# A change to a kernel

A Trainium2 kernel in raw Bass. Each change is traced through the code before it is run; then its result is given, and at the end why.

## The inputs

The reference program's inputs, by name, type and shape:

~~~text
L0_attn_x: float32 [2, 1024, 512]
L0_attn_w_q: float32 [512, 512]
L0_attn_w_k: float32 [512, 512]
L0_attn_w_v: float32 [512, 512]
L0_attn_w_o: float32 [512, 512]
L0_ffn_weight: float32 [512, 512]
L0_ffn_bias: float32 [512]
L0_ffn_ln_gamma: float32 [512]
L0_ffn_ln_beta: float32 [512]
~~~

## The kernel

This version passes the check below. Parts that the changes do not touch are left out, as marked.

~~~python
from contextlib import ExitStack
import concourse.bass as bass
from concourse import mybir
F32 = mybir.dt.float32
F16 = mybir.dt.float16
ALU = mybir.AluOpType
ACT = mybir.ActivationFunctionType
AX = mybir.AxisListType
BATCH, T, C, HEADS = 2, 1024, 512, 16
D = C // HEADS
P = 128
TILES = T // P
CC = C // P
HALF = 512
BLOCKS = T // HALF
GH = P // D
GROUPS = HEADS // GH
SETS = 3
LN_EPS = 1e-5
Q_EPS = 1e-5
W_SCALE = 64.0
QK_SCALE = 16.0
CTX_SCALE = 16.0
EXP_SCALE = float(D) ** -0.5 / (QK_SCALE * QK_SCALE)
MAX_SCALE = 2048.0
MASK_ROW = 3 * D
MAX_ROW = MASK_ROW + TILES
ROWS_A = MAX_ROW
ROWS_B = MAX_ROW + 2
STEPS = 48
ALL = BATCH * GROUPS
A_START, B_START = 6, 18
SUM_LAG, PV_LAG = 5, 7
P_PLACES = 4
A_ORDER = [(i, half) for i in range(TILES) for half in range(i // 4 + 1)]
A_UNITS = len(A_ORDER)
B_ORDER = [(half, j) for half in range(BLOCKS) for j in range(4 * half + 4)]
B_END = STEPS * (ALL + 1) + B_START + STEPS
LAST_STEP = B_END + PV_LAG + 6
O0_START = STEPS * ALL
O1_START = B_END - 20
CTX_STEPS = [B_START + STEPS * (g + 3) + 10 for g in range(GROUPS)]
def macaron(nc, x, w_q, w_k, w_v, w_o, w_f, bias, gamma, beta, cos_t, sin_t, ident_in, ident16_in,
            q_rows, k_rows, spread, out):
    ctx = ExitStack()
    with ctx:
        def sb(name, shape, dt):
            return ctx.enter_context(nc.sbuf_tensor(name, shape, dt))
        def sem(name):
            return ctx.enter_context(nc.semaphore(name))
        def each(name):
            return [sem(f"{name}{b}") for b in range(BATCH)]
        def dram(name, shape, dt):
            return nc.dram_tensor(name, shape, dt, kind="Internal").ap()
# ... lines 55 to 62 left out
        cos_s = sb("cos_s", [P, T], F32)
        sin_s = sb("sin_s", [P, T], F32)
        qst = sb("qst", [P, SETS, GH, T], F16)
        kst = sb("kst", [P, SETS, GH, T], F16)
        rhl = sb("rhl", [P, 2, 2, HALF], F16)
        t1 = sb("t1", [P, 2, HALF], F32)
# ... lines 69 to 72 left out
        ident16 = sb("ident16", [P, P], F16)
# ... lines 74 to 77 left out
        rot = sb("rot", [P, 2, HALF], F32)
# ... lines 79 to 84 left out
        rmax = sb("rmax", [P, HEADS * A_UNITS], F32)
        mparts = sb("mparts", [P, 2, 2, TILES], F16)
        mrows = sb("mrows", [2 * TILES, 2, P], F16)
        hold = sb("hold", [P, 12], F32)
        def flat(tile, n):
            part = tile[:, :, :] if n is None else tile[:, n, :, :]
            return part.rearrange("p h t -> p (h t)").bitcast(F32).rearrange("p (a b) -> p a b", a=4)
# ... lines 92 to 106 left out
        bank = [ctx.enter_context(nc.psum_tensor(f"bank{i}", [P, HALF], F32)) for i in range(8)]
        pa = bank[0:3]
# ... lines 109 to 111 left out
        pp = bank[7]
# ... lines 113 to 120 left out
        s_tables = sem("s_tables")
# ... lines 122 to 135 left out
        s_rstd = sem("s_rstd")
# ... lines 137 to 152 left out
        s_ffn3 = each("s_ffn3_")
        s_up3 = each("s_up3_")
        s_proj = sem("s_proj")
        s_rot = sem("s_rot")
        s_spread = [sem(f"s_spread{i}") for i in range(2)]
        s_rope = sem("s_rope")
        s_rh = sem("s_rh")
        s_rl = sem("s_rl")
        s_stack = [sem(f"s_stack{i}") for i in range(4)]
        s_qa = sem("s_qa")
        s_max = sem("s_max")
        s_mp = sem("s_mp")
        s_mtr = sem("s_mtr")
        s_mrows = sem("s_mrows")
# ... lines 167 to 175 left out
        s_cl = sem("s_cl")
        s_o = each("s_o")
        s_oup = each("s_oup")
# ... lines 179 to 185 left out
        block = ctx.enter_context(nc.Block())
        def proj_unit(k, lag=0):
            g, r = divmod(k - lag, STEPS)
            if 0 <= g < ALL and r % A_UNITS < 6:
                return g, r // A_UNITS, r % A_UNITS
        def proj_after(k, lag):
            u = proj_unit(k, lag)
            return u[:2] if u and u[2] == 5 else None
        def v_unit(k, lag=0):
            n, i = divmod(k - lag, 6)
            if 0 <= n < BATCH * TILES:
                return n // TILES, n % TILES, i
        def o_unit(k, lag=0):
            r, i = divmod(k - lag - O0_START, 12)
            if 0 <= r < TILES and i < 6:
                return 0, r, i
        def o_late(k, lag=0):
            r, i = divmod(k - lag - O1_START, 6)
            if 0 <= r < 4:
                return 1, r, i
        def a_unit(k):
            g, r = divmod(k - A_START, STEPS)
            if 1 <= g <= ALL:
                return g - 1, r // A_UNITS, *A_ORDER[r % A_UNITS]
        def max_head(k, lag):
            t = a_unit(k - lag)
            return t[:2] if t and t[2:] == A_ORDER[-1] else None
        def b_unit(k):
            g, r = divmod(k - B_START, STEPS)
            if 2 <= g < ALL + 2:
                half, j = B_ORDER[r // GH]
                q0 = max(half * HALF, j * P)
                return g - 2, r // GH, r % GH, half, j, q0, (half + 1) * HALF - q0
        def pv_step(k, lag):
            t = b_unit(k - lag)
            return (t[0], t[1], *t[3:]) if t and t[2] == 0 else None
        def ctx_half(k, lag=1):
            s = pv_step(k - lag, PV_LAG)
            return (s[0], s[2]) if s and s[3] == 4 * s[2] + 3 else None
# ... lines 225 to 228 left out
        X_STEP = [32 + n for n in range(4)] + [44 + n for n in range(4)]
        S3_STEP = [O0_START + 43, O0_START + 91]
        N3_STEP = [O0_START + 47, O0_START + 95]
        Y3_STEP = [O0_START + 55 + 2 * n for n in range(4)] + [O0_START + 97 + 2 * n for n in range(4)]
        F3_STEP = [O0_START + 65 + 4 * r for r in range(4)] + [O0_START + 107 + 4 * r for r in range(4)]
        def product_part(starts, k):
            for r, at in enumerate(starts):
                if at <= k < at + 3:
                    return r, k - at
        @block.sync
        def _(sp):
            def load_x(b, bl):
                sp.dma_start(rows[b][:, 4 * bl:4 * bl + 4, :],
                             x[b, bl * HALF:(bl + 1) * HALF, :].rearrange("(t p) c -> p t c", p=P)).then_inc(s_x[bl][b], 16)
            def load_w(i, w):
                sp.dma_start(stage[i], w.rearrange("(a p) o -> p a o", p=P)).then_inc(s_w[i], 16)
            def mask_rows(first_set, last_set):
                for stack, first, last, const in ((qst, MASK_ROW, MAX_ROW, q_rows), (kst, MASK_ROW, ROWS_B, k_rows)):
                    sp.dma_start(stack[first:last, first_set:last_set, :, :].rearrange("r s h t -> r (s h) t"),
                                 const.rearrange("r (a t) -> r a t", a=1).broadcast_to(
                                     [last - first, (last_set - first_set) * GH, T])).then_inc(s_rows[min(first_set, 1)], 16)
            def residual_out(b, bl):
                sp.wait_ge(s_up1[b], 4 * bl + 4)
                sp.dma_start(x1_dram[b][:, 4 * bl:4 * bl + 4, :], rows[b][:, 4 * bl:4 * bl + 4, :]).then_inc(s_x1out[bl][b], 16)
            def columns_out(bl):
                cols = slice(bl * HALF, (bl + 1) * HALF)
                sp.wait_ge(s_xl[1], 4 * bl + 4)
                sp.dma_start(xh_dram[:, :, cols], ch[:, :, cols]).then_inc(s_xout, 16)
                sp.dma_start(xl_dram[:, :, cols], cl[:, :, cols]).then_inc(s_xout, 16)
            def columns_in(bl):
                cols = slice(bl * HALF, (bl + 1) * HALF)
                sp.wait_ge(s_xout, 64)
                sp.wait_ge(s_proj, 4 * 3 + 2 * bl + 2)
                sp.dma_start(xh[:, :, cols], xh_dram[:, :, cols]).then_inc(s_xin[bl], 16)
                sp.dma_start(xl[:, :, cols], xl_dram[:, :, cols]).then_inc(s_xin[bl], 16)
            def context_out(g):
                sp.wait_ge(s_cl, 2 * g + 2)
                sp.dma_start(ch_dram[:, g, :], ch[:, g, :]).then_inc(s_cout[g], 16)
                sp.dma_start(cl_dram[:, g, :], cl[:, g, :]).then_inc(s_cout[g], 16)
            def context_in(bl):
                cols = slice(bl * HALF, (bl + 1) * HALF)
                for g in range(GROUPS):
                    sp.wait_ge(s_cout[g], 32)
                sp.wait_ge(s_proj, 4 * 7 + 2 * bl + 2)
                sp.dma_start(xh[:, :, cols], ch_dram[:, :, cols]).then_inc(s_cin[bl], 16)
                sp.dma_start(xl[:, :, cols], cl_dram[:, :, cols]).then_inc(s_cin[bl], 16)
            def store(b, r):
                sp.wait_ge(s_up3[b], r + 1)
                sp.dma_start(out[b, r * P:(r + 1) * P, :], resid[b][r // 4][:, r % 4, :]).then_inc(s_out, 16)
# ... lines 278 to 284 left out
            load_w(2, w_v)
            sp.dma_start(cos_s[:, :], cos_t).then_inc(s_tables, 16)
            sp.dma_start(sin_s[:, :], sin_t).then_inc(s_tables, 16)
            load_w(3, w_o)
            sp.wait_ge(s_wl, 2)
            mask_rows(0, 1)
            residual_out(0, 0)
            residual_out(0, 1)
            for k in range(LAST_STEP):
                if u := proj_after(k, 8):
                    g, m = u
                    n = 4 * g + m
                    sp.wait_ge(s_rl, n + 1)
                    if n >= 2:
                        g2, m2 = divmod(n - 2, 4)
                        sp.wait_ge(s_stack[m2], (g2 + 1) * 16)
                    low, again = (slice(0, 3, 2), 1) if m % 2 else (slice(0, 2), 2)
                    sp.dma_start(spread[n % 2, low].rearrange("a p t -> p a t"), rhl[:, n % 2, :, :]
                                 ).then_inc(s_spread[n % 2], 16)
                    sp.dma_start(spread[n % 2, again], rhl[:, n % 2, 0, :]).then_inc(s_spread[n % 2], 16)
                if u := proj_after(k, 11):
                    g, m = u
                    n = 4 * g + m
                    dst, cols = (kst if m % 2 else qst), slice(m // 2 * HALF, (m // 2 + 1) * HALF)
                    sp.wait_ge(s_spread[n % 2], (n // 2 + 1) * 32)
                    if g >= SETS:
                        sp.wait_ge(s_qb, STEPS * (g - SETS + 1))
                    sp.dma_start(dst[0:MASK_ROW, g % SETS, :, cols],
                                 spread[n % 2].rearrange("a (d h) t -> (a d) h t", h=GH)).then_inc(s_stack[m], 16)
                if e := max_head(k, 7):
                    g, h = e
                    n = GH * g + h
                    sp.wait_ge(s_mrows, n + 1)
                    sp.dma_start(qst[MAX_ROW:ROWS_B, g % SETS, h, :], mrows[:, n % 2, :]).then_inc(s_mdma[h], 16)
                for bl in range(BLOCKS):
                    if k == F1_STEP[4 * bl + 3] + 6:
                        residual_out(1, bl)
                    if k == X_STEP[4 * bl + 3] + 4:
                        columns_out(bl)
                    if k == STEPS * 3 + 20 + 24 * bl:
                        columns_in(bl)
                    if k == STEPS * 7 + 20 + 24 * bl:
                        context_in(bl)
                if k == X_STEP[7] + 4:
                    sp.wait_ge(s_wl, 4)
# ... lines 330 to 338 left out
                if k == B_END - STEPS + 4:
                    sp.wait_ge(s_qb, STEPS * 7)
                    for bl in range(BLOCKS):
                        sp.wait_ge(s_x1out[bl][1], 16)
# ... lines 343 to 352 left out
        def _(pool):
# ... lines 354 to 358 left out
            def rstd_of(b, bl, i):
                cols = slice(4 * bl, 4 * bl + 4)
                pool.wait_ge(s_var, i)
                pool.tensor_tensor(rstd[:, b, cols], var_e[:, b, cols], half_neg[:, :], ALU.pow).then_inc(s_rstd, 1)
            rstd_of(0, 0, 1)
            rstd_of(0, 1, 2)
            pool.wait_ge(s_bias, 32)
            pool.wait_ge(s_rstd, 2)
            pool.tensor_scalar(bias_rows[0:1, :], cf[0:1, :], -1.0, None, ALU.mult).then_inc(s_brow, 1)
            pool.wait_ge(s_brow, 1)
            pool.tensor_scalar(cf[32:33, :], cf[32:33, :], -1.0, None, ALU.mult).then_inc(s_brow, 1)
            pool.wait_ge(s_brow, 2)
            pool.tensor_copy(bias_rows[32:33, :], cf[32:33, :]).then_inc(s_brow, 1)
            pool.wait_ge(s_brow, 3)
            pool.tensor_tensor(bias_rows[32:33, :], cf[32:33, :], bias_rows[32:33, :], ALU.subtract).then_inc(s_brow, 1)
            pool.wait_ge(s_brow, 4)
            rstd_of(1, 0, 3)
            rstd_of(0, 0, 4)
            rstd_of(1, 1, 5)
            rstd_of(0, 1, 6)
            for k in range(LAST_STEP):
                for bl in range(BLOCKS):
                    if k == S2_STEP[bl] + 1:
                        rstd_of(1, bl, 7 + bl)
                    if k == S3_STEP[bl] + 1:
                        rstd_of(0, bl, 9 + bl)
                if u := proj_after(k, 3):
                    n = 4 * u[0] + u[1]
                    pool.wait_ge(s_rot, n + 1)
                    pool.tensor_tensor(t1[:, n % 2, :], t1[:, n % 2, :], rot[:, n % 2, :], ALU.add).then_inc(s_rope, 1)
                if u := proj_after(k, 7):
                    n = 4 * u[0] + u[1]
                    pool.wait_ge(s_rh, n + 1)
                    pool.tensor_tensor(rhl[:, n % 2, 1, :], t1[:, n % 2, :], rhl[:, n % 2, 0, :], ALU.subtract
                                       ).then_inc(s_rl, 1)
                if c := ctx_half(k, 5):
                    g, half = c
                    cols = slice(half * HALF, (half + 1) * HALF)
                    pool.wait_ge(s_ch, 2 * g + half + 1)
                    if g == 0:
                        pool.wait_ge(s_xout, 64)
                    if g >= GROUPS:
                        pool.wait_ge(s_cout[g - GROUPS], 32)
                    pool.tensor_tensor(cl[:, g % GROUPS, cols], cf[:, :], ch[:, g % GROUPS, cols], ALU.subtract).then_inc(s_cl, 1)
            rstd_of(1, 0, 11)
            rstd_of(1, 1, 12)
            pool.wait_ge(s_rstd, 12)
        @block.scalar
        def _(act):
            nc.scalar.preload_act_table_set("natural_log_exp_and_others")
            act.dma_start(ident[:, :], ident_in).then_inc(s_const, 16)
            act.dma_start(gam[:, :], gamma).then_inc(s_const, 16)
            act.dma_start(bet[:, :], beta).then_inc(s_const, 16)
            act.dma_start(ident16[:, :], ident16_in).then_inc(s_const, 16)
            act.dma_start(cf[0:1, :], bias).then_inc(s_bias, 16)
            act.dma_start(cf[32:33, :], bias).then_inc(s_bias, 16)
            def weight_high(i):
                act.wait_ge(s_w[i], 16)
                nc.scalar.activation(wh[:, i, :, :], stage[i], ACT.Copy, scale=W_SCALE).then_inc(s_wh, 1)
            def scale_shift(src, f_high, f_full, done):
                nc.scalar.activation(f_high, src[:, :], ACT.Identity, bias=bet[:, cc:cc + 1], scale=gam[:, cc:cc + 1])
                nc.scalar.activation(f_full, src[:, :], ACT.Identity, bias=bet[:, cc:cc + 1], scale=gam[:, cc:cc + 1]
                                     ).then_inc(done, 1)
            def columns1(b, n):
                nonlocal cc
                bl, cc = divmod(n, CC)
                act.wait_ge(s_ytr1[b], n + 1)
                if b:
                    act.wait_ge(s_fl1[0], n + 1)
                scale_shift(y1_bank[b][n], col_h[b][:, cc, bl * HALF:(bl + 1) * HALF], f1[b][bl][:, cc, :], s_f1[b])
            def columns3(b, n):
                nonlocal cc
                bl, cc = divmod(n, CC)
                act.wait_ge(s_ytr3[b], n + 1)
                if b:
                    act.wait_ge(s_ffn3[0], 4 * bl + 4)
                    act.wait_ge(s_pv, 12 * ALL)
                elif bl:
                    act.wait_ge(s_fl3[0], n - 3)
                scale_shift(y3_bank[b][n], xh[:, cc, bl * HALF:(bl + 1) * HALF], f3[b][bl][:, cc, :], s_f3[b])
            def x_high(b, n):
                bl, c2 = divmod(n, CC)
                act.wait_ge(s_xtr[b], n + 1)
                nc.scalar.activation(col_h[b][:, c2, bl * HALF:(bl + 1) * HALF], x_bank[b][n][:, :], ACT.Copy).then_inc(s_xh[b], 1)
# ... lines 443 to 452 left out
            for k in range(LAST_STEP):
# ... lines 454 to 463 left out
                if (v := v_unit(k, 1)) and v[2] == 5:
                    b, r, i = v
                    act.wait_ge(s_v[b], r + 1)
                    act.wait_ge(s_x1out[r // 4][b], 16)
                    nc.scalar.activation(rows[b][:, r, :], pv[r % 2][:, :], ACT.Copy, scale=1.0 / W_SCALE).then_inc(s_vs[b], 1)
                if t := b_unit(k):
                    g, st, h, half, j, q0, n = t
                    u = STEPS * g + GH * st + h
                    act.wait_ge(s_qb, u + 1)
                    if 12 * g + st >= P_PLACES:
                        act.wait_ge(s_pv, 12 * g + st + 1 - P_PLACES)
                    nc.scalar.activation(probs[:, st % P_PLACES, h, 0:n], pb[u % 2][:, 0:n], ACT.Exp,
                                         scale=EXP_SCALE).then_inc(s_eb, 1)
                if e := max_head(k, 6):
                    n = GH * e[0] + e[1]
                    act.wait_ge(s_mtr, n + 1)
                    if n >= 2:
                        g2, h2 = divmod(n - 2, GH)
                        act.wait_ge(s_mdma[h2], (g2 + 1) * 16)
                    nc.scalar.activation(mrows[:, n % 2, :], pp[0:2 * TILES, 0:P // 2].bitcast(F16), ACT.Copy).then_inc(s_mrows, 1)
                if u := proj_after(k, 6):
                    n = 4 * u[0] + u[1]
                    act.wait_ge(s_rope, n + 1)
                    if n >= 2:
                        act.wait_ge(s_spread[n % 2], (n // 2) * 32)
                    nc.scalar.activation(rhl[:, n % 2, 0, :], t1[:, n % 2, :], ACT.Copy).then_inc(s_rh, 1)
                if c := ctx_half(k, 0):
                    n = 2 * c[0] + c[1]
                    act.wait_ge(s_sum, 12 * c[0] + 4 + 8 * c[1])
                    if n:
                        act.wait_ge(s_cl, n)
                    nc.scalar.activation(cf[:, :], psum[:, :], ACT.Ln).then_inc(s_ln, 1)
                    act.wait_ge(s_ln, n + 1)
                    nc.scalar.activation(cf[:, :], cf[:, :], ACT.Exp, scale=-1.0).then_inc(s_rec, 1)
                if c := ctx_half(k, 4):
# ... lines 499 to 508 left out
        def _(dve):
            links = [0]
            def link(ins):
                links[0] += 1
                ins.then_inc(s_link, 1)
                dve.wait_ge(s_link, links[0])
            def statistics(b, bl, n, mul, add, src):
                for r in range(4):
                    last = nc.vector.bn_stats(stats[:, 4 * bl + r, :], src[:, r, :])
                    last = last.then_inc(s_link, 1)
                    links[0] += 1
                dve.wait_ge(s_link, links[0])
                nc.vector.memset(hold[:, n - 1:n], 0.0)
                for r in range(4 * bl, 4 * bl + 4):
                    nc.vector.bn_aggr(mv[:, b, r, :], stats[:, r, :]).then_inc(s_aggr, 1)
                dve.wait_ge(s_aggr, 4 * n)
                cols = slice(4 * bl, 4 * bl + 4)
                nc.vector.tensor_scalar(var_e[:, b, cols], mv[:, b, cols, 1], mul, add, ALU.mult, ALU.add).then_inc(s_var, 1)
            def normalize(b, bl, n, src, dst, done):
                dve.wait_ge(s_rstd, n)
                for r in range(4):
                    at = 4 * bl + r
                    nc.vector.tensor_scalar(dst[:, r, :], src[:, r, :], mv[:, b, at, 0:1], rstd[:, b, at:at + 1],
                                            ALU.subtract, ALU.mult).then_inc(done, 1)
            def f_low(n, f_full, f_high, f_lo, ready, done):
                bl, cc = divmod(n, CC)
                cols = slice(bl * HALF, (bl + 1) * HALF)
                dve.wait_ge(ready, n + 1)
                nc.vector.tensor_tensor(f_lo[:, cc, cols], f_full[bl][:, cc, :], f_high[:, cc, cols], ALU.subtract
                                        ).then_inc(done, 1)
            def ffn_update(r, banks, res, ready, done):
                dve.wait_ge(ready, r + 1)
                nc.vector.scalar_tensor_tensor(res[r // 4][:, r % 4, :], banks[r][:, :], -0.5, res[r // 4][:, r % 4, :],
                                               ALU.mult, ALU.add).then_inc(done, 1)
            def x_low(b, n):
                bl, cc = divmod(n, CC)
                dve.wait_ge(s_xh[b], n + 1)
                cols = slice(bl * HALF, (bl + 1) * HALF)
                nc.vector.tensor_tensor(col_l[b][:, cc, cols], x_bank[b][n][:, :], col_h[b][:, cc, cols], ALU.subtract
                                        ).then_inc(s_xl[b], 1)
            def attention_update(b, r):
                dve.wait_ge(s_o[b], r + 1)
                dve.wait_ge(s_x1in[b], 32)
                at = resid[b][r // 4][:, r % 4, :]
                nc.vector.scalar_tensor_tensor(at, o_bank[b][r][:, :], 1.0 / (CTX_SCALE * W_SCALE), at, ALU.mult, ALU.add
                                               ).then_inc(s_oup[b], 1)
            def weight_scale():
                dve.wait_ge(s_w[4], 16)
                nc.vector.tensor_reduce(sums[:, 0:1], wf_s, AX.XY, ALU.add, apply_absolute_value=True).then_inc(s_abs, 1)
            def ternary():
                dve.wait_ge(s_tot, 1)
                nc.vector.tensor_scalar(sums[:, 1:2], pp[:, 0:1], 1.0 / (C * C), Q_EPS, ALU.mult, ALU.add).then_inc(s_abs, 1)
                dve.wait_ge(s_abs, 2)
                nc.vector.tensor_scalar(sums[:, 2:3], sums[:, 1:2], 0.5, None, ALU.mult).then_inc(s_abs, 1)
                nc.vector.tensor_scalar(sums[:, 3:4], sums[:, 1:2], -0.5, None, ALU.mult).then_inc(s_abs, 1)
                dve.wait_ge(s_abs, 4)
                nc.vector.tensor_scalar(wtg, wf_s, sums[:, 2:3], None, ALU.is_gt).then_inc(s_abs, 1)
                dve.wait_ge(s_abs, 5)
                nc.vector.scalar_tensor_tensor(wt[:, :, :], wf_s, sums[:, 3:4], wtg, ALU.is_lt, ALU.subtract).then_inc(s_tern, 1)
            def weight_low(i, cc):
                dve.wait_ge(s_wh, i + 1)
                last = nc.vector.scalar_tensor_tensor(wl[:, i, cc, :], stage[i][:, cc, :], W_SCALE, wh[:, i, cc, :],
                                                      ALU.mult, ALU.subtract)
                if cc == CC - 1:
                    last.then_inc(s_wl, 1)
            TWICE = (1 + LN_EPS, LN_EPS * LN_EPS)
            ONCE = (1.0, LN_EPS)
# ... lines 576 to 608 left out
            for k in range(LAST_STEP):
# ... lines 610 to 625 left out
                for bl in range(BLOCKS):
# ... lines 627 to 632 left out
                    if k == S3_STEP[bl]:
                        dve.wait_ge(s_oup[0], 4 * bl + 4)
                        statistics(0, bl, 9 + bl, *TWICE, resid[0][bl])
                    if k == N3_STEP[bl]:
# ... lines 637 to 639 left out
                if t := a_unit(k):
                    g, h, i, half = t
                    u = k - A_START - STEPS
                    at = A_UNITS * (GH * (g % GROUPS) + h) + i + 4 * half
                    dve.wait_ge(s_qa, u + 1)
                    n = min(HALF, (i + 1) * P - half * HALF)
                    nc.vector.tensor_reduce(rmax[:, at:at + 1], pa[u % 3][:, 0:n], AX.X, ALU.max,
                                            negate=True).then_inc(s_max, 1)
                if u := proj_after(k, 1):
                    n = 4 * u[0] + u[1]
                    cols = slice(u[1] // 2 * HALF, (u[1] // 2 + 1) * HALF)
                    dve.wait_ge(s_proj, n + 1)
                    if n == 0:
                        dve.wait_ge(s_tables, 32)
                    if n >= 2:
                        dve.wait_ge(s_rl, n - 1)
                    nc.vector.tensor_tensor(t1[:, n % 2, :], pp[:, :], cos_s[:, cols], ALU.mult)
                for lag, first in ((1, 0), (2, P // 2)):
                    if u := proj_after(k, lag):
                        n, other = 4 * u[0] + u[1], P // 2 - first
                        cols = slice(u[1] // 2 * HALF, (u[1] // 2 + 1) * HALF)
                        last = nc.vector.tensor_tensor(rot[first:first + P // 2, n % 2, :], pp[other:other + P // 2, :],
                                                       sin_s[other:other + P // 2, cols], ALU.mult)
                        if first:
                            last.then_inc(s_rot, 1)
                if (o := o_unit(k, 1) or o_late(k, 1)) and o[2] == 5:
                    attention_update(o[0], o[1])
                if e := max_head(k, 1):
                    n = GH * e[0] + e[1]
                    s, at = n % 2, A_UNITS * (n % HEADS)
                    dve.wait_ge(s_max, A_UNITS * (n + 1))
                    if n >= 2:
                        dve.wait_ge(s_mtr, n - 1)
                    link(nc.vector.tensor_tensor(rmax[:, at + 4:at + 8], rmax[:, at + 4:at + 8],
                                                 rmax[:, at + 8:at + 12], ALU.min))
                    link(nc.vector.tensor_scalar(mparts[:, s, 0, :], rmax[:, at:at + 8], 1.0 / MAX_SCALE, None, ALU.mult))
                    nc.vector.scalar_tensor_tensor(mparts[:, s, 1, :], rmax[:, at:at + 8], 1.0 / MAX_SCALE,
                                                   mparts[:, s, 0, :], ALU.mult, ALU.subtract).then_inc(s_mp, 1)
                if c := ctx_half(k, 2):
                    n = 2 * c[0] + c[1]
# ... lines 680 to 701 left out
        def _(pe):
# ... lines 703 to 706 left out
            def transposed(dst, src, cc, done):
                for r in range(4):
                    last = nc.tensor.transpose(dst[:, r * P:(r + 1) * P], src[:, r, cc * P:(cc + 1) * P], ident[:, :])
                last.then_inc(done, 1)
            def product(dst, r, high, low, parts, done):
                for n in parts:
                    if n == 0:
                        last = nc.tensor.matmul(dst[:, :], ones16[:, :], bias_rows[:, :], start=True, stop=False)
                    else:
                        a, cc = divmod(n - 1, CC)
                        last = nc.tensor.matmul(dst[:, :], (high, low)[a][:, cc, r * P:(r + 1) * P], wt[:, cc, :],
                                                start=False, stop=(n == 2 * CC))
                if parts[-1] == 2 * CC:
                    last.then_inc(done, 1)
            def output_products(b, r, ns):
                high, low = ((xh, xl), (ch, cl))[b]
                for n in ns:
                    a, g = divmod(n, GROUPS)
                    last = nc.tensor.matmul(o_bank[b][r][:, :], (high, low)[PASSES[a][0]][:, g, r * P:(r + 1) * P],
                                            (wh, wl)[PASSES[a][1]][:, 3, g, :], start=(n == 0), stop=(n == 3 * GROUPS - 1))
                if ns[-1] == 3 * GROUPS - 1:
                    last.then_inc(s_o[b], 1)
            PASSES = [(0, 0), (1, 0), (0, 1)]
            THIRDS = [(0, 1, 2), (3, 4, 5), (6, 7, 8)]
# ... lines 731 to 743 left out
                transposed(x_bank[0][cc], y1[0][0], cc, s_xtr[0])
            xp, wp = (xh, xl), (wh, wl)
            evacuated = 0
            moved = 0
            for k in range(LAST_STEP):
                if k == 1:
                    pe.wait_ge(s_y2[0], 8)
                    for cc in range(CC):
                        transposed(x_bank[0][4 + cc], y1[0][1], cc, s_xtr[0])
                if t := b_unit(k):
# ... lines 754 to 758 left out
                        pe.wait_ge(s_eb, u - 1)
                    nc.tensor.matmul(pb[u % 2][:, 0:n], kst[0:ROWS_B, g % SETS, h, j * P:(j + 1) * P],
                                     qst[0:ROWS_B, g % SETS, h, q0:q0 + n], start=True, stop=True).then_inc(s_qb, 1)
                if t := a_unit(k):
                    g, h, i, half = t
                    u = k - A_START - STEPS
                    if h == 0:
                        for m in range(2 + 2 * (i // 4)):
                            pe.wait_ge(s_stack[m], (g + 1) * 16)
                        if g < 2:
                            pe.wait_ge(s_rows[g], 32)
                            pe.wait_ge(s_xl[1], 8)
                    if u >= 3:
                        pe.wait_ge(s_max, u - 2)
                    n = min(HALF, (i + 1) * P - half * HALF)
                    nc.tensor.matmul(pa[u % 3][:, 0:n], qst[0:ROWS_A, g % SETS, h, i * P:(i + 1) * P],
                                     kst[0:ROWS_A, g % SETS, h, half * HALF:half * HALF + n],
                                     start=True, stop=True).then_inc(s_qa, 1)
                if u := proj_unit(k):
                    g, m, i = u
                    if i == 0:
# ... lines 780 to 782 left out
                        if g == GROUPS:
                            pe.wait_ge(s_xin[m // 2], 32)
                        if evacuated:
                            pe.wait_ge(s_rot, evacuated)
                        if moved:
                            pe.wait_ge(s_mrows, moved)
                    og = g % GROUPS
                    for n in (2 * i, 2 * i + 1):
                        a, cc = divmod(n, CC)
                        xw, ww = PASSES[a]
                        last = nc.tensor.matmul(pp[:, :], wp[ww][:, m % 2, cc, og * P:(og + 1) * P],
                                                xp[xw][:, cc, m // 2 * HALF:(m // 2 + 1) * HALF],
                                                start=(n == 0), stop=(n == 3 * CC - 1))
                    if i == 5:
                        last.then_inc(s_proj, 1)
                        evacuated += 1
                if o := o_unit(k):
                    b, r, i = o
                    if i == 0:
                        pe.wait_ge(s_rot, evacuated)
                        pe.wait_ge(s_mrows, moved)
                        pe.wait_ge(s_wl, 4)
                        pe.wait_ge(s_cin[r // 4], 32)
                        if r:
                            pe.wait_ge(s_oup[0], r)
                    output_products(0, r, (2 * i, 2 * i + 1))
                if o := o_late(k):
                    b, r, i = o
                    if i == 0 and r == 0:
                        pe.wait_ge(s_mrows, moved)
                        pe.wait_ge(s_max, STEPS * ALL)
                        pe.wait_ge(s_cl, 2 * ALL - 1)
                        pe.wait_ge(s_oup[0], TILES)
                    if i == 0 and r >= 2:
                        pe.wait_ge(s_oup[1], r - 1)
                    output_products(1, r, (2 * i, 2 * i + 1))
                if v := v_unit(k):
# ... lines 820 to 834 left out
                for n in range(8):
# ... lines 836 to 848 left out
                    if k == Y3_STEP[n]:
                        pe.wait_ge(s_y3[0], 4 * (n // 4) + 4)
                        pe.wait_ge(s_max, STEPS * ALL)
                        if n in (2, 3, 6, 7):
                            pe.wait_ge(s_f3[0], n - 1)
                        elif n >= 4:
                            pe.wait_ge(s_up3[0], n - 1)
# ... lines 856 to 868 left out
                        if r % 4 >= 2:
                            pe.wait_ge(s_up3[0], r - 1)
                    product(f3_bank[0][r], r, xh, xl, THIRDS[i], s_ffn3[0])
                if e := max_head(k, 5):
                    n = GH * e[0] + e[1]
                    pe.wait_ge(s_rot, evacuated)
                    if k > O0_START:
                        pe.wait_ge(s_oup[0], (k - O0_START - 6) // 12 + 1)
                    pe.wait_ge(s_mp, n + 1)
                    if moved:
                        pe.wait_ge(s_mrows, moved)
                    nc.tensor.transpose(pp[0:2 * TILES, 0:P // 2].bitcast(F16),
                                        mparts[:, n % 2, :, :].rearrange("p a t -> p (a t)"),
                                        ident16[:, :]).then_inc(s_mtr, 1)
                    moved += 1
                if t := pv_step(k, SUM_LAG):
                    g, st, half, j, q0, n = t
                    pe.wait_ge(s_eb, STEPS * g + GH * (st + 1))
                    if st == 0 and g % GROUPS == 0:
                        pe.wait_ge(s_vs[g // GROUPS], TILES)
                    if j == 0 and (g or half):
                        pe.wait_ge(s_ln, 2 * g + half)
                    if g == 0 and st == 0:
                        pe.wait_ge(s_vs[1], TILES)
                    for h in range(GH):
                        last = nc.tensor.matmul(psum[h * D:(h + 1) * D, q0 - half * HALF:HALF], ones[:, 0:D],
# ... lines 895 to 940 left out
_INS = ["L0_attn_x", "L0_attn_w_q", "L0_attn_w_k", "L0_attn_w_v", "L0_attn_w_o", "L0_ffn_weight",
# ... lines 942 to 959 left out
def _by_halves(w):
    return w.reshape(GROUPS, GH, 2, D // 2, C).transpose(0, 2, 3, 1, 4).reshape(C, C)
def kernel(**inputs):
# ... lines 963 to 973 left out
    for name, a in named:
        arrays[f"in_{name}_dram"] = a
        args.append(nc.dram_tensor(f"in_{name}_dram", a.shape, _mybir.dt.from_np(a.dtype), kind="ExternalInput").ap())
    out = nc.dram_tensor("out_0_dram", (BATCH, T, C), F32, kind="ExternalOutput").ap()
    spread = nc.dram_tensor("spread", (2, 3, P, HALF), F16, kind="Internal").ap()
# ... lines 979 to 982 left out
~~~

## The check

Each version is built for the chip and then run in the instruction-level simulator with its race detector on. The run must end, and the outputs must be finite and agree with the reference within bounds. A version can fail by a data race, a semaphore race, a deadlock, NaN or inf, wrong values, a read of memory that it has not written, or a refusal by the build. The simulator fills memory that was never written with NaN and refuses most reads of bytes that still belong to an earlier tile. The race detector takes semaphore waits and drains, with what follows from them, as order. Queue order serves between TensorE's matmuls and transposes, except in the row-tile case below; on another engine it does not order a compute instruction's write after an earlier compute instruction's read, whatever the distance. It also counts as data races, when nothing orders them, two engines on one PSUM bank and 32-partition quadrant, reads included; two matmuls from different row tiles of one tiling mode into one bank and quadrant; and two Pool instructions in which different Q7 cores both read or both write the same 16 partitions, the cores being counted from each operand's start partition. A wait on an engine's compute instruction covers its earlier compute instructions. Most reads of SBUF or PSUM bytes last written under another tensor's name are refused, padding included.

## Change 1, to the kernel above

~~~diff
--- before.py
+++ after.py
@@ -29,9 +29,11 @@
 ROWS_B = MAX_ROW + 2
 STEPS = 48
 ALL = BATCH * GROUPS
-A_START, B_START = 6, 18
+A_START, B_START = 11, 20
 SUM_LAG, PV_LAG = 5, 7
 P_PLACES = 4
+SLOTS = [(0,), (1,), (2,), (3,), (4, 5), (6,), (7,), (8,), (9,), (10, 11)]
+MAX_PLACE = 5
 A_ORDER = [(i, half) for i in range(TILES) for half in range(i // 4 + 1)]
 A_UNITS = len(A_ORDER)
 B_ORDER = [(half, j) for half in range(BLOCKS) for j in range(4 * half + 4)]
@@ -153,6 +155,7 @@
         s_ffn3 = each("s_ffn3_")
         s_up3 = each("s_up3_")
         s_proj = sem("s_proj")
+        s_copy = sem("s_copy")
         s_rot = sem("s_rot")
         s_spread = [sem(f"s_spread{i}") for i in range(2)]
         s_rope = sem("s_rope")
@@ -186,11 +189,11 @@
         block = ctx.enter_context(nc.Block())
         def proj_unit(k, lag=0):
             g, r = divmod(k - lag, STEPS)
-            if 0 <= g < ALL and r % A_UNITS < 6:
+            if 0 <= g < ALL and r % A_UNITS < len(SLOTS):
                 return g, r // A_UNITS, r % A_UNITS
         def proj_after(k, lag):
             u = proj_unit(k, lag)
-            return u[:2] if u and u[2] == 5 else None
+            return u[:2] if u and u[2] == len(SLOTS) - 1 else None
         def v_unit(k, lag=0):
             n, i = divmod(k - lag, 6)
             if 0 <= n < BATCH * TILES:
@@ -207,6 +210,10 @@
             g, r = divmod(k - A_START, STEPS)
             if 1 <= g <= ALL:
                 return g - 1, r // A_UNITS, *A_ORDER[r % A_UNITS]
+        def a_bank(u):
+            return pa[(u + max(0, (u - MAX_PLACE) // A_UNITS)) % 3]
+        def max_bank(n):
+            return pa[(A_UNITS * (n + 1) + MAX_PLACE + n) % 3]
         def max_head(k, lag):
             t = a_unit(k - lag)
             return t[:2] if t and t[2:] == A_ORDER[-1] else None
@@ -229,8 +236,8 @@
         X_STEP = [32 + n for n in range(4)] + [44 + n for n in range(4)]
         S3_STEP = [O0_START + 43, O0_START + 91]
         N3_STEP = [O0_START + 47, O0_START + 95]
-        Y3_STEP = [O0_START + 55 + 2 * n for n in range(4)] + [O0_START + 97 + 2 * n for n in range(4)]
-        F3_STEP = [O0_START + 65 + 4 * r for r in range(4)] + [O0_START + 107 + 4 * r for r in range(4)]
+        Y3_STEP = [O0_START + 70 + 2 * n for n in range(4)] + [O0_START + 97 + 2 * n for n in range(4)]
+        F3_STEP = [O0_START + 80 + 4 * r for r in range(4)] + [O0_START + 107 + 4 * r for r in range(4)]
         def product_part(starts, k):
             for r, at in enumerate(starts):
                 if at <= k < at + 3:
@@ -291,7 +298,7 @@
             residual_out(0, 0)
             residual_out(0, 1)
             for k in range(LAST_STEP):
-                if u := proj_after(k, 8):
+                if u := proj_after(k, 11):
                     g, m = u
                     n = 4 * g + m
                     sp.wait_ge(s_rl, n + 1)
@@ -302,7 +309,7 @@
                     sp.dma_start(spread[n % 2, low].rearrange("a p t -> p a t"), rhl[:, n % 2, :, :]
                                  ).then_inc(s_spread[n % 2], 16)
                     sp.dma_start(spread[n % 2, again], rhl[:, n % 2, 0, :]).then_inc(s_spread[n % 2], 16)
-                if u := proj_after(k, 11):
+                if u := proj_after(k, 14):
                     g, m = u
                     n = 4 * g + m
                     dst, cols = (kst if m % 2 else qst), slice(m // 2 * HALF, (m // 2 + 1) * HALF)
@@ -311,7 +318,7 @@
                         sp.wait_ge(s_qb, STEPS * (g - SETS + 1))
                     sp.dma_start(dst[0:MASK_ROW, g % SETS, :, cols],
                                  spread[n % 2].rearrange("a (d h) t -> (a d) h t", h=GH)).then_inc(s_stack[m], 16)
-                if e := max_head(k, 7):
+                if e := max_head(k, 8):
                     g, h = e
                     n = GH * g + h
                     sp.wait_ge(s_mrows, n + 1)
@@ -321,9 +328,9 @@
                         residual_out(1, bl)
                     if k == X_STEP[4 * bl + 3] + 4:
                         columns_out(bl)
-                    if k == STEPS * 3 + 20 + 24 * bl:
+                    if k == STEPS * 3 + 24 + 24 * bl:
                         columns_in(bl)
-                    if k == STEPS * 7 + 20 + 24 * bl:
+                    if k == STEPS * 7 + 24 + 24 * bl:
                         context_in(bl)
                 if k == X_STEP[7] + 4:
                     sp.wait_ge(s_wl, 4)
@@ -376,17 +383,36 @@
             rstd_of(0, 0, 4)
             rstd_of(1, 1, 5)
             rstd_of(0, 1, 6)
+            roots = 6
+            lows = 0
             for k in range(LAST_STEP):
                 for bl in range(BLOCKS):
                     if k == S2_STEP[bl] + 1:
                         rstd_of(1, bl, 7 + bl)
+                        roots = 7 + bl
                     if k == S3_STEP[bl] + 1:
                         rstd_of(0, bl, 9 + bl)
-                if u := proj_after(k, 3):
+                        roots = 9 + bl
+                if u := proj_after(k, 2):
                     n = 4 * u[0] + u[1]
-                    pool.wait_ge(s_rot, n + 1)
+                    cols = slice(u[1] // 2 * HALF, (u[1] // 2 + 1) * HALF)
+                    pool.wait_ge(s_copy, n + 1)
+                    if n == 0:
+                        pool.wait_ge(s_tables, 32)
+                    else:
+                        pool.wait_ge(s_rl, n)
+                    pool.wait_ge(s_rstd, roots)
+                    if lows:
+                        pool.wait_ge(s_cl, lows)
+                    for first in (0, P // 2):
+                        other = P // 2 - first
+                        pool.tensor_tensor(rot[first:first + P // 2, n % 2, :], t1[other:other + P // 2, n % 2, :],
+                                           sin_s[other:other + P // 2, cols], ALU.mult).then_inc(s_rot, 1)
+                        pool.wait_ge(s_rot, 3 * n + (2 if first else 1))
+                    pool.tensor_tensor(t1[:, n % 2, :], t1[:, n % 2, :], cos_s[:, cols], ALU.mult).then_inc(s_rot, 1)
+                    pool.wait_ge(s_rot, 3 * n + 3)
                     pool.tensor_tensor(t1[:, n % 2, :], t1[:, n % 2, :], rot[:, n % 2, :], ALU.add).then_inc(s_rope, 1)
-                if u := proj_after(k, 7):
+                if u := proj_after(k, 9):
                     n = 4 * u[0] + u[1]
                     pool.wait_ge(s_rh, n + 1)
                     pool.tensor_tensor(rhl[:, n % 2, 1, :], t1[:, n % 2, :], rhl[:, n % 2, 0, :], ALU.subtract
@@ -400,6 +426,7 @@
                     if g >= GROUPS:
                         pool.wait_ge(s_cout[g - GROUPS], 32)
                     pool.tensor_tensor(cl[:, g % GROUPS, cols], cf[:, :], ch[:, g % GROUPS, cols], ALU.subtract).then_inc(s_cl, 1)
+                    lows = 2 * g + half + 1
             rstd_of(1, 0, 11)
             rstd_of(1, 1, 12)
             pool.wait_ge(s_rstd, 12)
@@ -466,6 +493,12 @@
                     act.wait_ge(s_v[b], r + 1)
                     act.wait_ge(s_x1out[r // 4][b], 16)
                     nc.scalar.activation(rows[b][:, r, :], pv[r % 2][:, :], ACT.Copy, scale=1.0 / W_SCALE).then_inc(s_vs[b], 1)
+                if u := proj_after(k, 1):
+                    n = 4 * u[0] + u[1]
+                    act.wait_ge(s_proj, n + 1)
+                    if n >= 2:
+                        act.wait_ge(s_rl, n - 1)
+                    nc.scalar.activation(t1[:, n % 2, :], pp[:, :], ACT.Copy).then_inc(s_copy, 1)
                 if t := b_unit(k):
                     g, st, h, half, j, q0, n = t
                     u = STEPS * g + GH * st + h
@@ -474,14 +507,14 @@
                         act.wait_ge(s_pv, 12 * g + st + 1 - P_PLACES)
                     nc.scalar.activation(probs[:, st % P_PLACES, h, 0:n], pb[u % 2][:, 0:n], ACT.Exp,
                                          scale=EXP_SCALE).then_inc(s_eb, 1)
-                if e := max_head(k, 6):
+                if e := max_head(k, 7):
                     n = GH * e[0] + e[1]
                     act.wait_ge(s_mtr, n + 1)
                     if n >= 2:
                         g2, h2 = divmod(n - 2, GH)
                         act.wait_ge(s_mdma[h2], (g2 + 1) * 16)
-                    nc.scalar.activation(mrows[:, n % 2, :], pp[0:2 * TILES, 0:P // 2].bitcast(F16), ACT.Copy).then_inc(s_mrows, 1)
-                if u := proj_after(k, 6):
+                    nc.scalar.activation(mrows[:, n % 2, :], max_bank(n)[0:2 * TILES, 0:P // 2].bitcast(F16), ACT.Copy).then_inc(s_mrows, 1)
+                if u := proj_after(k, 8):
                     n = 4 * u[0] + u[1]
                     act.wait_ge(s_rope, n + 1)
                     if n >= 2:
@@ -643,25 +676,8 @@
                     at = A_UNITS * (GH * (g % GROUPS) + h) + i + 4 * half
                     dve.wait_ge(s_qa, u + 1)
                     n = min(HALF, (i + 1) * P - half * HALF)
-                    nc.vector.tensor_reduce(rmax[:, at:at + 1], pa[u % 3][:, 0:n], AX.X, ALU.max,
+                    nc.vector.tensor_reduce(rmax[:, at:at + 1], a_bank(u)[:, 0:n], AX.X, ALU.max,
                                             negate=True).then_inc(s_max, 1)
-                if u := proj_after(k, 1):
-                    n = 4 * u[0] + u[1]
-                    cols = slice(u[1] // 2 * HALF, (u[1] // 2 + 1) * HALF)
-                    dve.wait_ge(s_proj, n + 1)
-                    if n == 0:
-                        dve.wait_ge(s_tables, 32)
-                    if n >= 2:
-                        dve.wait_ge(s_rl, n - 1)
-                    nc.vector.tensor_tensor(t1[:, n % 2, :], pp[:, :], cos_s[:, cols], ALU.mult)
-                for lag, first in ((1, 0), (2, P // 2)):
-                    if u := proj_after(k, lag):
-                        n, other = 4 * u[0] + u[1], P // 2 - first
-                        cols = slice(u[1] // 2 * HALF, (u[1] // 2 + 1) * HALF)
-                        last = nc.vector.tensor_tensor(rot[first:first + P // 2, n % 2, :], pp[other:other + P // 2, :],
-                                                       sin_s[other:other + P // 2, cols], ALU.mult)
-                        if first:
-                            last.then_inc(s_rot, 1)
                 if (o := o_unit(k, 1) or o_late(k, 1)) and o[2] == 5:
                     attention_update(o[0], o[1])
                 if e := max_head(k, 1):
@@ -744,7 +760,6 @@
                 transposed(x_bank[0][cc], y1[0][0], cc, s_xtr[0])
             xp, wp = (xh, xl), (wh, wl)
             evacuated = 0
-            moved = 0
             for k in range(LAST_STEP):
                 if k == 1:
                     pe.wait_ge(s_y2[0], 8)
@@ -759,6 +774,13 @@
                         pe.wait_ge(s_eb, u - 1)
                     nc.tensor.matmul(pb[u % 2][:, 0:n], kst[0:ROWS_B, g % SETS, h, j * P:(j + 1) * P],
                                      qst[0:ROWS_B, g % SETS, h, q0:q0 + n], start=True, stop=True).then_inc(s_qb, 1)
+                if e := max_head(k, MAX_PLACE + 1):
+                    n = GH * e[0] + e[1]
+                    pe.wait_ge(s_max, A_UNITS * (n + 1) + (MAX_PLACE - 2 if n + 1 < GH * ALL else 0))
+                    pe.wait_ge(s_mp, n + 1)
+                    nc.tensor.transpose(max_bank(n)[0:2 * TILES, 0:P // 2].bitcast(F16),
+                                        mparts[:, n % 2, :, :].rearrange("p a t -> p (a t)"),
+                                        ident16[:, :]).then_inc(s_mtr, 1)
                 if t := a_unit(k):
                     g, h, i, half = t
                     u = k - A_START - STEPS
@@ -768,10 +790,15 @@
                         if g < 2:
                             pe.wait_ge(s_rows[g], 32)
                             pe.wait_ge(s_xl[1], 8)
-                    if u >= 3:
+                    heads, turn = divmod(u - MAX_PLACE, A_UNITS)
+                    if heads > 0 and turn == 2:
+                        pe.wait_ge(s_mrows, heads)
+                    elif heads > 0 and turn < 2:
+                        pe.wait_ge(s_max, u - 1)
+                    elif u >= 3:
                         pe.wait_ge(s_max, u - 2)
                     n = min(HALF, (i + 1) * P - half * HALF)
-                    nc.tensor.matmul(pa[u % 3][:, 0:n], qst[0:ROWS_A, g % SETS, h, i * P:(i + 1) * P],
+                    nc.tensor.matmul(a_bank(u)[:, 0:n], qst[0:ROWS_A, g % SETS, h, i * P:(i + 1) * P],
                                      kst[0:ROWS_A, g % SETS, h, half * HALF:half * HALF + n],
                                      start=True, stop=True).then_inc(s_qa, 1)
                 if u := proj_unit(k):
@@ -783,24 +810,21 @@
                         if g == GROUPS:
                             pe.wait_ge(s_xin[m // 2], 32)
                         if evacuated:
-                            pe.wait_ge(s_rot, evacuated)
-                        if moved:
-                            pe.wait_ge(s_mrows, moved)
+                            pe.wait_ge(s_copy, evacuated)
                     og = g % GROUPS
-                    for n in (2 * i, 2 * i + 1):
+                    for n in SLOTS[i]:
                         a, cc = divmod(n, CC)
                         xw, ww = PASSES[a]
                         last = nc.tensor.matmul(pp[:, :], wp[ww][:, m % 2, cc, og * P:(og + 1) * P],
                                                 xp[xw][:, cc, m // 2 * HALF:(m // 2 + 1) * HALF],
                                                 start=(n == 0), stop=(n == 3 * CC - 1))
-                    if i == 5:
+                    if i == len(SLOTS) - 1:
                         last.then_inc(s_proj, 1)
                         evacuated += 1
                 if o := o_unit(k):
                     b, r, i = o
                     if i == 0:
-                        pe.wait_ge(s_rot, evacuated)
-                        pe.wait_ge(s_mrows, moved)
+                        pe.wait_ge(s_copy, evacuated)
                         pe.wait_ge(s_wl, 4)
                         pe.wait_ge(s_cin[r // 4], 32)
                         if r:
@@ -809,7 +833,7 @@
                 if o := o_late(k):
                     b, r, i = o
                     if i == 0 and r == 0:
-                        pe.wait_ge(s_mrows, moved)
+                        pe.wait_ge(s_mrows, GH * ALL)
                         pe.wait_ge(s_max, STEPS * ALL)
                         pe.wait_ge(s_cl, 2 * ALL - 1)
                         pe.wait_ge(s_oup[0], TILES)
@@ -849,6 +873,7 @@
                     if k == Y3_STEP[n]:
                         pe.wait_ge(s_y3[0], 4 * (n // 4) + 4)
                         pe.wait_ge(s_max, STEPS * ALL)
+                        pe.wait_ge(s_mrows, GH * ALL)
                         if n in (2, 3, 6, 7):
                             pe.wait_ge(s_f3[0], n - 1)
                         elif n >= 4:
@@ -869,18 +894,6 @@
                         if r % 4 >= 2:
                             pe.wait_ge(s_up3[0], r - 1)
                     product(f3_bank[0][r], r, xh, xl, THIRDS[i], s_ffn3[0])
-                if e := max_head(k, 5):
-                    n = GH * e[0] + e[1]
-                    pe.wait_ge(s_rot, evacuated)
-                    if k > O0_START:
-                        pe.wait_ge(s_oup[0], (k - O0_START - 6) // 12 + 1)
-                    pe.wait_ge(s_mp, n + 1)
-                    if moved:
-                        pe.wait_ge(s_mrows, moved)
-                    nc.tensor.transpose(pp[0:2 * TILES, 0:P // 2].bitcast(F16),
-                                        mparts[:, n % 2, :, :].rearrange("p a t -> p (a t)"),
-                                        ident16[:, :]).then_inc(s_mtr, 1)
-                    moved += 1
                 if t := pv_step(k, SUM_LAG):
                     g, st, half, j, q0, n = t
                     pe.wait_ge(s_eb, STEPS * g + GH * (st + 1))
~~~

### Trace

1. Hunks in order.
- `A_START, B_START` go from 6, 18 to 11, 20; `SLOTS` (10 steps for 12 matmuls) and `MAX_PLACE = 5` are new.
- New semaphore `s_copy`.
- `proj_unit` spans 10 steps; `proj_after` fires from step 9.
- `a_bank`, `max_bank` index `pa`.
- First halves of `Y3_STEP`, `F3_STEP` move by 15.
- SP: lags 11, 14, 8; `columns_in` and `context_in` move by 4.
- Pool: rope products move here, reading `t1`, `sin_s`, `cos_s`, writing `rot`, `t1`; `s_rot` counts 3 per unit; `roots`, `lows`; the `rhl` low part at lag 9.
- ACT: new copy `pp` to `t1` (`s_copy`); `mrows` read from `max_bank(n)` at lag 7; `rhl` high at lag 8.
- DVE: reduce reads `a_bank(u)`; rope block removed.
- PE: `moved` removed; max transpose goes to `max_bank(n)` at lag 6; new waits on `s_max`, `s_mrows`, `s_copy`.

2. Step numbers. Projection n = 4g+m ends at k = 12n+9. ACT copy 12n+10, Pool rope 12n+11, ACT `rhl` high 12n+17, Pool low 12n+18, spread 12n+20, stack 12n+23. Score unit u runs at k = 59+u. Head n ends at u = 12n+11, so its transpose stands at u-time 12n+17, printed ahead of the score matmul of that step; ACT reads it at 12n+18, SP sends it at 12n+19.

3. Bank rotation. `a_bank(u)`: u=0..16 gives u%3; u=17 gives 18%3=0; u=18 bank 1; u=19 bank 2. `max_bank(0)` = 17%3 = 2. For head 1: u=28 gives 29%3=2, `max_bank(1)` = 30%3=0, u=29 gives 31%3=1. The transpose takes one place in the cycle. Is the earlier reader done? The place three before is u = 12n+14, needing `s_max` ≥ 12n+15, and the wait is `A_UNITS * (n + 1) + (MAX_PLACE - 2 ...)` = 12n+15. u=17 reuses the bank of u=15 and waits `s_max, u - 1` = 16; u=18 reuses u=16 and waits 17; u=19 reuses the transpose bank and waits `s_mrows, heads` = 1; u=20 reuses u=17 and waits `u - 2` = 18. For n=31 the wait is 384, every reduce. ACT reads after `s_mtr, n + 1`; the next DVE read of that bank follows `s_qa`, which follows `s_mrows`. No two engines share a `pa` bank unordered.

4. Bank `pp`. The removed waits on `s_rot` and `s_mrows` guarded DVE and ACT readers. The one projection reader is now the ACT copy, and both `proj_unit` and `o_unit` carry `pe.wait_ge(s_copy, evacuated)`. The last projection ends at k=381, before `O0_START` = 384. `o_late` and `Y3_STEP` wait for `s_mrows` 32. The bank assignments `o_bank`, `y3_bank`, `f3_bank` and `pv` are left out.

5. Buffer `t1`. The ACT copy of n waits `s_rl, n - 1`, the low part of n−2, which is the last reader of that slot and itself followed `s_rh`. On Pool each `rot` half is followed by a wait: 3n+1, then 3n+2; the `cos_s` product overwrites `t1` only after both, and the add waits 3n+3. `rot` slot n%2 was last read by the add of n−2, covered by `pool.wait_ge(s_rl, n)`, since the low part of n−1 comes later in the Pool queue. `rhl` high keeps `s_spread` (n//2)·32. Every byte has a writer before its reader.

6. Pool operands. `rot`, `t1`, `sin_s`, `cos_s` are all SBUF, and the two inputs start at the same partition `other`. The output starts at `first`, 64 partitions away. The Trainium skill, "GPSIMD Engine Reference", states that each core works on its own 16 partitions for `tensor_tensor`; whether an output that starts elsewhere than the inputs is refused, the Trainium skill does not say. The check counts cores from each operand's start partition, which treats operands singly. A refusal remains possible and is not shown by a printed line.

7. Pool neighbours under the core rule. With `first = 0`, core 0 reads partitions 64–79 and writes 0–15; with `first = 64`, core 0 reads 0–15 and writes 64–79. A full-width instruction reads or writes 64–79 with core 4, so `first = 0` clashes in reads and `first = 64` in writes with any unordered full-width instruction. The same skill page warns that consecutive Pool instructions are no barrier between cores. Do earlier full-width instructions stay unordered?
- Add of n−1 and low part of n−1 (k = 12n+6): `s_rl, n`.
- `rstd_of`: `s_rstd, roots`, and `roots` is updated at the top of the step, ahead of the rope block.
- `cl` subtract: `s_cl, lows`, with `lows = 2 * g + half + 1`, its running count. A subtract in the same step is printed after the block.
- For n=0: `s_rstd` 6 covers the whole prologue.
Later instructions follow the waits at 3n+1 and 3n+2. Each clash is ordered.

8. Wait cycles. For `h == 0`, group g, the first score unit is at k = 48g+59 and needs stacks m=0,1, issued at 48g+23 and 48g+35. Unit `i=4` is the fifth of `A_ORDER`, k = 48g+63, and needs m=3, issued at 48g+36+23 = 48g+59. That stack DMA waits `s_qb, STEPS * (g - SETS + 1)`; B group g−3 runs from 20+48(g−1) to 48g+19, earlier than the first stack at 48g+23. The stack overwrite of set g%3 is thus ordered after those B matmuls, which follow the score matmuls of g−3 (ending 48g−38) in PE order. B group g, head h starts at 48g+116+h; the max rows of head h leave at 70+48g+12h+8, for h=3 at 48g+114, two steps before the group begins. The `s_mdma` wait sits in left-out lines 754–758. The `mrows` DMA into `qst[MAX_ROW:ROWS_B]` follows `s_mtr`, later on PE than B of g−3.

9. `columns_in(bl)`: k = 168 waits `s_proj` 14, projection 13 ending at 165; k = 192 waits 16, ending at 189, and is needed at `g == GROUPS`, m=2, k=216; bl=0 is needed at 192. `context_in`: 360 needs 30 (357), 384 needs 32 (381); `o_unit` r=0 needs only `s_cin[0]`. `CTX_STEPS` shift by 2: g=3 at 318, ahead of 360.

10. Tail. The last score unit is at k=442, the last transpose at 448, the ACT read at 449. `Y3_STEP[0]` = 454 waits `s_mrows` 32, already issued. F3 first half starts at 464, 468, 472, 476, after `Y3_STEP[3]` = 460; the last ends at 478. `Y3_STEP[4]` = 481 waits `s_up3[0]` 3 and `s_y3[0]` 8 from `N3_STEP[1]` = 479, both earlier. `B_END` = 500, `O1_START` = 480; `o_late` waits `s_cl` 15. Group 7, half 0 ends at st=3, k=464, +7 +5 gives the subtract at 476. `s_oup[0]` 8 comes from step 474. The DVE max step waits `s_mtr, n - 1`, issued at u-time 12n−7, before 12n+12.

11. Weighing. Every printed wait points at an increment issued earlier, the bank cycle closes, and the counts of `s_rot`, `s_copy`, `s_max`, `s_mrows` match. No SBUF is added. The riskiest new access is the Pool `rot` product across a 64-partition offset: its ordering is closed by `pool.wait_ge(s_rot, 3 * n + (2 if first else 1))` with the `s_rl`, `s_rstd` and `s_cl` waits, while its acceptance by the build is not settled by a printed line. A second risk lies in the left-out bank sharing at the tail. The forecast is a pass.

Verdict before the run: it passes the check (chance of passing: 66 in 100).

### Result

The version passed the check. It also gave the right result on a Trainium2 chip.

## Why change 1 passed

A near version failed with a data race:

~~~text
RaceCondition: Serialization hazard (Pool instruction with Q7 core 4 reading SBUF partitions 64-79 then Pool instruction with Q7 core 0 reading SBUF partitions 64-79): the earlier instruction is Pool instruction #24 and engine Pool is only synchronized with Pool instructions through #23 when the current instruction issues; two Q7 cores both reading, or both writing, the same 16 SBUF partitions at the same time can corrupt data and hang the Pool engine (seen on trn2 hardware). Make the Pool engine wait for the earlier instruction's completion before it issues the current one.
Earlier instruction:
[cut]
~~~

From that version to this one:

~~~diff
--- before.py
+++ after.py
@@ -384,10 +384,14 @@
             rstd_of(1, 1, 5)
             rstd_of(0, 1, 6)
+            roots = 6
+            lows = 0
             for k in range(LAST_STEP):
                 for bl in range(BLOCKS):
                     if k == S2_STEP[bl] + 1:
                         rstd_of(1, bl, 7 + bl)
+                        roots = 7 + bl
                     if k == S3_STEP[bl] + 1:
                         rstd_of(0, bl, 9 + bl)
+                        roots = 9 + bl
                 if u := proj_after(k, 2):
                     n = 4 * u[0] + u[1]
@@ -396,4 +400,9 @@
                     if n == 0:
                         pool.wait_ge(s_tables, 32)
+                    else:
+                        pool.wait_ge(s_rl, n)
+                    pool.wait_ge(s_rstd, roots)
+                    if lows:
+                        pool.wait_ge(s_cl, lows)
                     for first in (0, P // 2):
                         other = P // 2 - first
@@ -418,4 +427,5 @@
                         pool.wait_ge(s_cout[g - GROUPS], 32)
                     pool.tensor_tensor(cl[:, g % GROUPS, cols], cf[:, :], ch[:, g % GROUPS, cols], ALU.subtract).then_inc(s_cl, 1)
+                    lows = 2 * g + half + 1
             rstd_of(1, 0, 11)
             rstd_of(1, 1, 12)
~~~

The weak place is the Pool product into `rot[first:first + P // 2, n % 2, :]`. For `first = 0` both inputs start at partition 64. The deciding rule comes from the check and the message: cores count from each operand's start partition, and two cores must not both read, or both write, the same 16 partitions unordered. Core 0 here reads 64-79, which a full-width Pool instruction reads with core 4.

The message names no lines. The earlier instruction is likely the `rhl` low subtract of unit n−1 (step 12n+6). The add before it was already covered, since ACT waits on `s_rope` before its later `s_copy` increment; that fits "through #23" against #24. `pool.wait_ge(s_rl, n)` closes this pair. `s_rstd, roots` and `s_cl, lows` do the same for `rstd_of` and the `cl` subtract; dropping only those is not run.

The original kernel had the same subtract, but its half-offset products ran on VectorE, so no offset Pool read followed it.

The Trainium skill, "GPSIMD Engine Reference", warns of a read after another core's write. The message covers two reads and has core 0 on 64-79. On trn2 this has been seen to corrupt data and hang the engine, as the message says; the near version was not run on a chip.

The trace in hindsight. Step 7 decided it: it applied the core rule to the `first = 0` read of partitions 64-79 and named the `s_rl`, `s_rstd` and `s_cl` waits that the near version lacked.

The result settles the doubt of step 6: the build accepts an output 64 partitions away from the inputs, and the chip run gave the right result. It also settles, for the check, the bank sharing at the tail.

Steps 4 and 10 rested on left-out bank assignments (`o_bank`, `y3_bank`, `f3_bank`), and step 8 on an unseen `s_mdma` wait.

To carry over. When an operation whose operands start at a nonzero partition moves onto Pool, list every Pool instruction that can stand before or after it and in which different Q7 cores would both read, or both write, the same 16 partitions, and check that a wait on a completion semaphore or an explicit drain separates each pair, even where both only read.
